# A change to a kernel

A Trainium2 kernel in raw Bass. Each change is traced through the code before it is run; then its result is given, and at the end why.

## The inputs

The reference program's inputs, by name, type and shape:

~~~text
x: float32 [32, 64, 128]
ctx_1024: float32 [32, 1601, 128]
L0_xattn_qkv_w: float32 [384, 128]
L0_xattn_qkv_b: float32 [384]
L0_xattn_sa_out_w: float32 [128, 128]
L0_xattn_sa_out_b: float32 [128]
L0_xattn_in_proj_w: float32 [384, 128]
L0_xattn_in_proj_b: float32 [384]
L0_xattn_mha_out_w: float32 [128, 128]
L0_xattn_mha_out_b: float32 [128]
L0_xattn_lin1_w: float32 [512, 128]
L0_xattn_lin1_b: float32 [512]
L0_xattn_lin2_w: float32 [128, 512]
L0_xattn_lin2_b: float32 [128]
L0_xattn_ln1_g: float32 [128]
L0_xattn_ln1_b: float32 [128]
L0_xattn_ln2_g: float32 [128]
L0_xattn_ln2_b: float32 [128]
L0_xattn_ln3_g: float32 [128]
L0_xattn_ln3_b: float32 [128]
L0_attn_wq: float32 [128, 128]
L0_attn_w_down: float32 [128, 64]
L0_attn_wk_up: float32 [64, 128]
L0_attn_wv_up: float32 [64, 128]
L0_attn_wo: float32 [128, 128]
L0_ffn_gate_weight: float32 [32, 128]
L0_ffn_e_score_correction_bias: float32 [32]
L0_ffn_experts_gate_up: float32 [32, 128, 128]
L0_ffn_experts_down: float32 [32, 128, 64]
L0_ffn_shared_gate_w: float32 [128, 128]
L0_ffn_shared_up_w: float32 [128, 128]
L0_ffn_shared_down_w: float32 [128, 128]
L1_xattn_W_Q: float32 [128, 128]
L1_xattn_b_Q: float32 [128]
L1_xattn_W_K: float32 [128, 128]
L1_xattn_b_K: float32 [128]
L1_xattn_W_V: float32 [128, 128]
L1_xattn_b_V: float32 [128]
L1_xattn_W_O: float32 [128, 128]
L1_xattn_b_O: float32 [128]
L1_attn_Wq: float32 [128, 128]
L1_attn_bq: float32 [128]
L1_attn_Wk: float32 [128, 128]
L1_attn_bk: float32 [128]
L1_attn_Wv: float32 [128, 128]
L1_attn_bv: float32 [128]
L1_attn_Wo: float32 [128, 128]
L1_attn_bo: float32 [128]
L1_attn_Ws1: float32 [128, 64]
L1_attn_bs1: float32 [64]
L1_attn_Ws2: float32 [64, 1]
L1_attn_bs2: float32 [1]
L1_ffn_W_in: float32 [2040, 128]
L1_ffn_b_in: float32 [2040]
L1_ffn_W_out: float32 [128, 2040]
~~~

## The kernel

This version passes the check below. Parts that the changes do not touch are left out, as marked.

~~~python
from contextlib import ExitStack
import numpy as np
import concourse.bass as bass
from concourse import mybir
ALU = mybir.AluOpType
ACT = mybir.ActivationFunctionType
AX = mybir.AxisListType
F32 = mybir.dt.float32
BF16 = mybir.dt.bfloat16
B, S, D, NK = 32, 64, 128, 1601
N = B * S
CH = 512
NC = N // CH
EPS = 1e-5
MASKED = -1e30
E, EI, TOPK, NG, TOPG = 32, 64, 6, 8, 4
GS = E // NG
ROUTE_SCALE = 2.5
# ... lines 19 to 21 left out
RAW = 96
ROWS = 98
# ... lines 24 to 27 left out
SLOTS = 4
# ... lines 29 to 139 left out
def kernel_body(nc, xT, ctxT, wpack, bpack, experts, picks, trees, outT):
    ctx = ExitStack()
    with ctx:
# ... lines 143 to 145 left out
        def sem(name):
            if name not in sems:
                sems[name] = ctx.enter_context(nc.semaphore(name))
            return sems[name]
        ps = ctx.enter_context(nc.psum_tensor("ps", [128, 8, 512], F32))
# ... lines 151 to 153 left out
        T = sb("T", [128, N], F32)
        ABO = sb("ABO", [128, 8192], F32)
        A = ABO[:, 0:N]
        Bt = ABO[:, N:2 * N]
        C = sb("C", [128, N], F32)
        QS = sb("QS", [128, 4, N], BF16)
        HL = sb("HL", [128, 2, N], BF16)
        HLQ = ABO[:, 2 * N:3 * N].bitcast(BF16).rearrange("p (a n) -> p a n", a=2)
        CT = sb("CT", [128, 2, NK], F32)
        KST = sb("KST", [128, 3, 4, NK], BF16)
        KSA = KST[:, :, :, :].rearrange("p a g k -> p (a g k)")[:, 0:4 * N].rearrange("p (g n) -> p g n", g=4)
        V = sb("V", [128, 2, len(KTILES), 144], F32)
        QW = sb("QW", [128, 8, 8 * S], BF16)
        HM = sb("HM", [128, 2], BF16)
        Pb = sb("Pb", [128, 4, 1024], F32)
        BV = sb("BV", [128, 4], F32)
        MX = sb("MX", [128, 2, 32], F32)
        MG = sb("MG", [128, 2, 8], F32)
        MH = sb("MH", [128, 2, 16, 2], BF16)
# ... lines 173 to 178 left out
        def w(name, a=0, b=None, rows=128):
            o, n = W_AT[name]
            return W[0:rows, o + a:o + (n if b is None else b)]
        def wb(name, rows=128):
            o, n = B_AT[name]
            return WB[0:rows, o:o + n]
# ... lines 185 to 187 left out
        def ck(t, c):
            return t[:, c * CH:(c + 1) * CH]
# ... lines 190 to 193 left out
        def spread(role, eng, call, c, ready):
            spread_s = sem("spread")
            if role == "pe":
                eng.wait_ge(*ready)
                for i in range(4):
                    mm = nc.tensor.matmul(hi_bank(c)[:, i * 128:(i + 1) * 128],
                                          COL[:, 4 * c + i:4 * c + i + 1].broadcast_to([128, 128]), w("ident"),
                                          start=True, stop=True)
                mm.then_inc(spread_s, 1)
            return spread_s, NC * call + 1
        def layernorm(role, eng, call, src, dst, ready, gain=None, shift=None, banks_ready=None):
# ... lines 205 to 213 left out
            def pe_variance(c):
                eng.wait_ge(sq_s, n + c + 1)
                for i in range(4):
                    t = 4 * c + i
                    mm = nc.tensor.matmul(hi_bank(c)[:, i:i + 1], C[:, t * 128:(t + 1) * 128], w("mean", 0, 1),
                                          start=True, stop=True)
                mm.then_inc(var_s, 1)
            def pe_spread(c):
                spread(role, eng, rows, c, (rc_s, n + c + 1))
            def act_square(c):
                eng.wait_ge(mean_s, n + c + 1)
                nc.scalar.activation(ck(C, c), lo_bank(c), ACT.Square).then_inc(sq_s, 1)
# ... lines 226 to 237 left out
            def dve_scale(c):
                eng.wait_ge(xc_s, n + c + 1)
                eng.wait_ge(sem("spread"), first + c)
                if gain is None:
                    nc.vector.tensor_tensor(ck(dst, c), ck(dst, c), hi_bank(c), ALU.mult).then_inc(out_s, 1)
                else:
                    nc.vector.scalar_tensor_tensor(ck(dst, c), ck(dst, c), bias(gain), hi_bank(c),
                                                   ALU.mult, ALU.mult).then_inc(scaled_s, 1)
# ... lines 246 to 294 left out
        def split_halves(role, eng, call, done, stacked, kind, by_act=()):
            stacked_s = sem(f"halves_{kind}")
            parts, order = (HLQ, (0, 0, 1)) if kind == "q" else (HL, (0, 1, 0))
            if role == "sp" or role == "act" and by_act:
                eng.wait_ge(done[0], done[1] + NC - 1)
                for g in by_act if role == "act" else [g for g in range(4) if g not in by_act]:
                    for h in range(2):
# ... lines 302 to 307 left out
                        eng.dma_start(stacked[row + 34:row + 50, g, :], parts[c0:c0 + 16, order[2], :]).then_inc(stacked_s, 16)
            return stacked_s, (call + 1) * 16 * 16
        def project_split(role, eng, call, weights, bname, ready, parts, bank=lo_bank):
            pe_s, hi_s, lo_s = sem("proj_sum"), sem("proj_hi"), sem("proj_lo")
            n = call * NC
            for c in range(NC):
                if role == "pe":
                    eng.wait_ge(ready[0], ready[1] + c)
                    nc.tensor.matmul(bank(c), weights, ck(T, c), start=True, stop=True).then_inc(pe_s, 1)
# ... lines 317 to 320 left out
                if role == "dve":
                    eng.wait_ge(hi_s, n + c + 1)
                    nc.vector.scalar_tensor_tensor(ck(parts[:, 1, :], c), bank(c), bias(bname), ck(parts[:, 0, :], c),
                                                   ALU.add, ALU.subtract).then_inc(lo_s, 1)
            return lo_s, n + 1
        def load_context(role, eng, att, item):
            if role == "sp":
                eng.dma_start(CT[:, item, :], ctxT[item]).then_inc(sem(f"cross_ctx{item}"), 16)
        def cross_attention(role, eng, att, part, bname, inputs_ready=None, banks_ready=None):
# ... lines 330 to 342 left out
            SUM = att.sum_bank
# ... lines 344 to 364 left out
            def unit(b, x):
                return b * NE + x
# ... lines 367 to 369 left out
            def buffer(b, x):
# ... lines 371 to 379 left out
            def pe_values(b, j):
                job = (b, "V", j)
                banks_free(job)
                for i, tile in enumerate(att.vjobs[j]):
                    k0, n = att.tiles[tile]
                    mm = nc.tensor.matmul(heads_out(work(job)[0:n, i * D:(i + 1) * D]), context(b)[:, k0:k0 + n],
                                          heads(w(f"{t}_v")), start=True, stop=True)
                mm.then_inc(filled, 1)
            def heads_out(x):
                return x.rearrange("p (h e) -> p h e", e=att.d)
            def pe_maxima(b, j):
# ... lines 391 to 396 left out
                if att.halved:
                    for h in range(2):
                        mm = nc.tensor.matmul(work(job)[:, h, 0:n], QW[half[h], b % 3, g * 128:(g + 1) * 128],
                                              KST[half[h], b % 3, g, c0:c0 + n], start=True, stop=True,
                                              tile_position=(64 * h, 0))
                else:
                    mm = nc.tensor.matmul(work(job)[:, 0:n], QW[0:RAW, b % 3, g * 128:(g + 1) * 128],
                                          KST[0:RAW, b % 3, g, c0:c0 + n], start=True, stop=True)
                mm.then_inc(filled, 1)
            def pe_shift_rows(b, j):
# ... lines 407 to 410 left out
                for g in range(4):
                    for h in range(2) if att.halved else (None,):
                        unit_at, row = (g, 96) if h is None else (2 * g + h, 32 + 64 * h)
                        mm = nc.tensor.matmul(work(job)[row:row + 2, g * 128:(g + 1) * 128], MH[:, b % 2, unit_at, :],
                                              wb("ident16"), start=True, stop=True, tile_position=(0, row))
                mm.then_inc(filled, 1)
            def pe_scores(b, x):
# ... lines 418 to 424 left out
                for ti, tile in enumerate(att.exps[x]):
                    k0, n = att.tiles[tile]
                    for g in range(4):
                        if att.halved:
                            for h in range(2):
                                mm = nc.tensor.matmul(out[0:n, h, g * 128:(g + 1) * 128], KST[half[h], b % 3, g, k0:k0 + n],
                                                      QW[half[h], b % 3, g * 128:(g + 1) * 128], start=True, stop=True,
                                                      tile_position=(64 * h, 0))
                        else:
                            mm = nc.tensor.matmul(out[0:n, ti, g * 128:(g + 1) * 128], KST[0:ROWS, b % 3, g, k0:k0 + n],
                                                  QW[0:ROWS, b % 3, g * 128:(g + 1) * 128], start=True, stop=True)
                mm.then_inc(scores, 1)
            def pe_product(b, x):
# ... lines 438 to 443 left out
                eng.wait_ge(exps, units + unit(b, x) + 1)
                for ti, tile in enumerate(att.exps[x]):
                    _, n = att.tiles[tile]
                    for r, quad, h0, nh, v0, oc in att.groups:
                        m = nh * (att.d + 1)
                        mm = nc.tensor.matmul(
# ... lines 450 to 453 left out
                mm.then_inc(pv, 1)
            def pe_value_bias():
                for r, quad, h0, nh, v0, oc in att.groups:
                    m = nh * (att.d + 1)
                    mm = nc.tensor.matmul(ps[32 * quad:32 * quad + m, SUM, r:r + 1], w(f"{t}_vb", v0, v0 + m),
                                          w("mean", 0, 1), start=True, stop=True, skip_group_check=True,
                                          tile_position=(0, 32 * quad))
                mm.then_inc(bv_rows, 1)
            def pe_value_bias_out():
                eng.wait_ge(bv_cols, past + 1)
                for r in range(2):
                    mm = nc.tensor.matmul(ps[:, SUM, 8:9], w(f"{t}_o", r * D, (r + 1) * D), BV[:, r:r + 1],
                                          start=(r == 0), stop=(r == 1))
                mm.then_inc(bv_out, 1)
            def act_exp(b, x):
                n = att.tiles[att.exps[x][0]][1]
                banks = len(att.exps[x]) * att.W // 512
                if unit(b, x) >= 4:
                    eng.wait_ge(pv, units + unit(b, x) - 3)
                eng.wait_ge(scores, units + unit(b, x) + 1)
# ... lines 474 to 483 left out
            def act_values(b, j):
# ... lines 485 to 490 left out
                nc.scalar.activation(
                    V[0:n, b % 2, ts[0]:ts[0] + len(ts), 0:att.NV].rearrange("p t (h e) -> p t h e", h=att.H)[:, :, :, 0:att.d],
                    work(job)[0:n, 0:len(ts) * D].rearrange("p (t h e) -> p t h e", t=len(ts), h=att.H),
                    ACT.Copy).then_inc(freed["act"], 1)
            def act_output(b):
                eng.wait_ge(pv, units + (b + 1) * NE)
                nc.scalar.activation(Oall[:, b, :], ps[:, SUM, 0:att.NO], ACT.Copy).then_inc(oev, 1)
            def act_shift_rows(b):
# ... lines 499 to 501 left out
                nc.scalar.activation(QW[row:row + 2, b % 3, :], work(job)[row:row + 2, :], ACT.Copy).then_inc(freed["act"], 1)
            def dve_keys_low(b, j):
# ... lines 504 to 506 left out
                nc.vector.scalar_tensor_tensor(keys(b)[:, 1, c0:c0 + n], work(job)[:, 0:n], bias(f"bk{t[-1]}"),
                                               keys(b)[:, 0, c0:c0 + n], ALU.add, ALU.subtract).then_inc(freed["dve"], 1)
# ... lines 509 to 522 left out
            def dve_shift(b):
# ... lines 524 to 533 left out
                nc.vector.scalar_tensor_tensor(MH[:, b % 2, 0:att.units, 0], top, -2.0, top, ALU.mult, ALU.add).then_inc(mx, 1)
                eng.wait_ge(mx, 2 * items + 2 * b + 2)
                nc.vector.scalar_tensor_tensor(MH[:, b % 2, 0:att.units, 1], top, -1.0, MH[:, b % 2, 0:att.units, 0],
                                               ALU.mult, ALU.subtract).then_inc(negm, 1)
# ... lines 538 to 541 left out
            def pool_queries(b):
# ... lines 543 to 548 left out
                nc.gpsimd.tensor_tensor(
                    QW[0:rows, b % 3, :].rearrange("p (g h q) -> p g h q", g=4, h=2),
                    QS[0:rows, :, b * S:(b + 1) * S].unsqueeze(2).broadcast_to([rows, 4, 2, S]),
                    mask.unsqueeze(1).unsqueeze(3).broadcast_to([rows, 4, 2, S]), ALU.mult).then_inc(qbuilt, 1)
# ... lines 553 to 682 left out
        def self_attention(role, eng, att, q_stacked, k_stacked, src, banks_ready):
# ... lines 684 to 725 left out
            def pe_maxima(p):
# ... lines 727 to 729 left out
                for u in range(2):
                    for g in range(4):
                        for h in range(2):
                            mm = nc.tensor.matmul(work(("M", p, h))[:, (u * 4 + g) * S:(u * 4 + g + 1) * S],
# ... lines 734 to 736 left out
                mm.then_inc(filled, 2)
            def pe_shift_rows(p):
                eng.wait_ge(negm, before + p + 1)
                for u in range(2):
                    bank_free(("R", p, u))
                    for g in range(4):
                        for h in range(2):
                            row = 32 + 64 * h
                            mm = nc.tensor.matmul(work(("R", p, u))[row:row + 2, g * 128:(g + 1) * 128],
                                                  MH[:, p % 2, h * 8 + u * 4 + g, :], wb("ident16"),
                                                  start=True, stop=True, tile_position=(0, row))
                    mm.then_inc(filled, 1)
            def pe_scores(p):
# ... lines 750 to 754 left out
                for g in range(4):
                    for u in range(2):
                        for h in range(2):
                            mm = nc.tensor.matmul(
# ... lines 759 to 761 left out
                mm.then_inc(scores, 1)
            def pe_product(p):
# ... lines 764 to 769 left out
                for r, quad, h0, nh, v0, oc in att.groups:
                    m = nh * (att.d + 1)
                    for u in range(2):
                        mm = nc.tensor.matmul(
# ... lines 774 to 776 left out
                mm.then_inc(pv, 1)
# ... lines 778 to 789 left out
            def act_output(p):
                eng.wait_ge(pv, before + p + 1)
                nc.scalar.activation(Oall[:, 2 * p:2 * p + 2, :], ps[:, 2:4, 0:att.NO], ACT.Copy).then_inc(oev, 1)
# ... lines 793 to 806 left out
            def dve_shift(p):
# ... lines 808 to 812 left out
                nc.vector.scalar_tensor_tensor(MH[:, p % 2, :, 0], top, -2.0, top, ALU.mult, ALU.add).then_inc(mx, 1)
                eng.wait_ge(mx, before + p + 1)
                nc.vector.scalar_tensor_tensor(MH[:, p % 2, :, 1], top, -1.0, MH[:, p % 2, :, 0],
                                               ALU.mult, ALU.subtract).then_inc(negm, 1)
# ... lines 817 to 888 left out
        def attention_out(role, eng, att, call, wname, den, bname, dst, residual):
# ... lines 890 to 892 left out
            outputs = (sem("cross_oev"), B * (1 + (att is XA1))) if att.cross else (sem("self_oev"), B // 2 * (1 + (att is SA1)))
# ... lines 894 to 906 left out
            def bank(r, c):
# ... lines 908 to 912 left out
            for c in range(NC):
# ... lines 914 to 920 left out
                if role == "dve":
                    done = 0
                    for r in range(2):
                        for h in range(1, att.blocks[r]):
# ... lines 925 to 928 left out
                            nc.vector.scalar_tensor_tensor(
                                by_item(sel(r, c)), block(r, h, c), W[:, ms + 4 * r + h:ms + 4 * r + h + 1],
                                by_item(sel(r, c)), ALU.mult, ALU.add).then_inc(sel_s, 1)
                            done += 1
                if role == "pe":
# ... lines 934 to 936 left out
                    for r in range(2):
                        mm = nc.tensor.matmul(ps[32 * c:32 * c + 32, 4, :], w(den, r * 32, r * 32 + 32), sel(r, c),
                                              start=(r == 0), stop=(r == 1), tile_position=(0, 32 * c))
                    mm.then_inc(den_s, 1)
# ... lines 941 to 943 left out
            if role == "act":
                eng.wait_ge(rec_s, call + 1)
                for c in range(NC):
                    nc.scalar.activation(own(c), REC, ACT.Copy, scale=W[:, quad + c:quad + c + 1]).then_inc(own_s, 1)
# ... lines 948 to 954 left out
            for c in range(NC):
                if role == "pe":
                    if c + 1 < NC:
                        spread_heads(c + 1)
                    for r in range(2):
                        eng.wait_ge(on_s, 2 * (n + c) + r + 1)
                        mm = nc.tensor.matmul(lo_bank(c), w(wname, r * D, (r + 1) * D), sel(r, c),
                                              start=(r == 0), stop=(r == 1))
                    mm.then_inc(pe_s, 1)
            for c in range(NC + 1):
                if role == "dve" and c < NC:
                    for r in range(2):
                        eng.wait_ge(spread_s, 2 * (n + c) + r + 1)
                        nc.vector.tensor_tensor(sel(r, c), sel(r, c), bank(r, c), ALU.mult).then_inc(on_s, 1)
                if role == "dve" and c > 0:
                    p = c - 1
                    eng.wait_ge(pe_s, n + p + 1)
                    if bname is None:
                        ins = nc.vector.tensor_tensor(ck(dst, p), lo_bank(p), ck(residual, p), ALU.add)
                    else:
                        shift = BV[:, 2:3] if att.cross else bias(bname)
                        ins = nc.vector.scalar_tensor_tensor(ck(dst, p), lo_bank(p), shift, ck(residual, p),
                                                             ALU.add, ALU.add)
                    ins.then_inc(out_s, 1)
            return out_s, n + 1
        def diagonal_attention(role, eng, ready):
# ... lines 981 to 983 left out
            for c in range(NC):
# ... lines 985 to 991 left out
                if role == "dve":
                    eng.wait_ge(s["qev"], c + 1)
                    eng.wait_ge(s["k"], c + 1)
                    nc.vector.scalar_tensor_tensor(ck(A, c), hi_bank(c), bias("c_bk"), ck(A, c),
                                                   ALU.add, ALU.mult).then_inc(s["prod"], 1)
            for c in range(NC):
                if role == "pe":
                    eng.wait_ge(s["prod"], c + 1)
                    nc.tensor.matmul(lo_bank(c), w("c_v"), ck(T, c), start=True, stop=True).then_inc(s["v"], 1)
                    for i in range(4):
                        t = 4 * c + i
                        mm = nc.tensor.matmul(hi_bank(c // 2 * 2)[:, t % 8:t % 8 + 1], A[:, t * 128:(t + 1) * 128],
                                              w("ones", 0, 1), start=True, stop=True)
                    if c % 2:
                        mm.then_inc(s["s"], 1)
# ... lines 1007 to 1009 left out
            for h in range(2):
                cols = slice(8 * h, 8 * h + 8)
                if role == "dve":
# ... lines 1013 to 1016 left out
                    nc.vector.scalar_tensor_tensor(COL[:, cols], hi_bank(2 * h)[:, 0:8], root, DEV[:, cols],
                                                   ALU.mult, ALU.subtract).then_inc(s["rel"], 1)
# ... lines 1019 to 1021 left out
            for h in range(2):
                cols = slice(8 * h, 8 * h + 8)
                if role == "dve":
# ... lines 1025 to 1027 left out
                    nc.vector.tensor_tensor(COL[:, cols], COL[:, cols], DEV[:, cols], ALU.mult).then_inc(s["p"], 1)
            for c in range(NC):
                spread_s, first = spread(role, eng, 1, c, (s["p"], c // 2 + 1))
            for c in range(NC):
                if role == "dve":
                    eng.wait_ge(s["vev"], c + 1)
                    eng.wait_ge(spread_s, first + c)
                    nc.vector.tensor_tensor(ck(A, c), ck(Bt, c), hi_bank(c), ALU.mult).then_inc(s["an"], 1)
# ... lines 1036 to 1083 left out
        def rotary(role, eng, call, wname, rows, srcT, ready, parts, sums):
# ... lines 1085 to 1088 left out
            for c in range(NC):
                if role == "pe":
# ... lines 1091 to 1093 left out
                    nc.tensor.matmul(lo_bank(c), w(wname, 0, D, rows=rows), srcT[0:rows, c * CH:(c + 1) * CH],
                                     start=True, stop=True)
                    nc.tensor.matmul(hi_bank(c), w(wname, D, 2 * D, rows=rows), srcT[0:rows, c * CH:(c + 1) * CH],
                                     start=True, stop=True).then_inc(s["pe"], 1)
                if role == "dve":
                    def tab(k):
                        return W[:, o + k * S:o + (k + 1) * S].unsqueeze(1).broadcast_to([128, nb, S])
                    eng.wait_ge(s["pe"], n + c + 1)
                    nc.vector.tensor_tensor(ck(sums, c).rearrange("p (b q) -> p b q", b=nb),
                                            lo_bank(c).rearrange("p (b q) -> p b q", b=nb), tab(0), ALU.mult
                                            ).then_inc(s["cos"], 1)
                    nc.vector.tensor_tensor(ck(Bt, c).rearrange("p (b q) -> p b q", b=nb),
                                            hi_bank(c).rearrange("p (b q) -> p b q", b=nb), tab(1), ALU.mult
# ... lines 1107 to 1110 left out
                if role == "act":
                    eng.wait_ge(s["rot"], n + c + 1)
                    nc.scalar.activation(ck(parts[:, 0, :], c), ck(sums, c), ACT.Copy).then_inc(s["hi"], 1)
                if role == "pool":
                    eng.wait_ge(s["hi"], n + c + 1)
                    nc.gpsimd.tensor_tensor(ck(parts[:, 1, :], c), ck(sums, c), ck(parts[:, 0, :], c),
                                            ALU.subtract).then_inc(s["lo"], 1)
            return s["lo"], n + 1
        def moe_stage(role, eng, ready):
            s = {k: sem(f"moe_{k}") for k in ("logit", "score", "chain", "parts", "turned", "weights", "gu", "gate",
                                             "hid", "mid", "down", "out", "xhi", "xlo", "whi", "wlo")}
            NT = N // 128
            at = [0]
            def area(n):
                at[0] += n
                return ABO[:, at[0] - n:at[0]]
            SC = area(NT * E).rearrange("p (t e) -> p t e", t=NT)
            SFC = area(NT * E).rearrange("p (t e) -> p t e", t=NT)
            GSC = area(NT * 12).rearrange("p (t e) -> p t e", t=NT)
            GM8 = area(NT * 8).rearrange("p (t e) -> p t e", t=NT)
            GR = area(NT * 12).rearrange("p (t e) -> p t e", t=NT)
            GM = area(NT * 8).rearrange("p (t e) -> p t e", t=NT)
            MK = area(NT * 34).rearrange("p (t e) -> p t e", t=NT)
            MK8 = area(NT * 8).rearrange("p (t e) -> p t e", t=NT)
# ... lines 1135 to 1145 stand in the diff
                for t in range(NT):
                    mm = nc.tensor.matmul(ps[:, 0, t * E:(t + 1) * E], T[:, t * 128:(t + 1) * 128], w("gate"),
                                          start=True, stop=True)
                mm.then_inc(s["logit"], 1)
            if role == "act":
                eng.wait_ge(s["logit"], 1)
                nc.scalar.activation(SC, ps[:, 0, :].rearrange("p (t e) -> p t e", t=NT), ACT.Sigmoid
                                     ).then_inc(s["score"], 1)
                for c in range(NC):
                    eng.wait_ge(ready[0], ready[1] + c)
                    nc.scalar.activation(ck(XP[:, 0, :], c), ck(T, c), ACT.Copy).then_inc(s["xhi"], 1)
            if role == "pool":
                for c in range(NC):
                    eng.wait_ge(s["xhi"], c + 1)
                    nc.gpsimd.tensor_tensor(ck(XP[:, 1, :], c), ck(T, c), ck(XP[:, 0, :], c), ALU.subtract
                                            ).then_inc(s["xlo"], 1)
            if role == "dve":
                n = [0]
                def link(ins, wait=True):
                    n[0] += 1
                    ins.then_inc(s["chain"], 1)
                    if wait:
                        eng.wait_ge(s["chain"], n[0])
                eng.wait_ge(s["score"], 1)
                link(nc.vector.tensor_tensor(SFC, SC, w("gate_b").unsqueeze(1).broadcast_to([128, NT, E]), ALU.add))
                link(nc.vector.memset(GSC[:, :, NG:12], BIG))
                link(nc.vector.memset(MK[:, :, E:34], BIG))
                link(nc.vector.reduce_max(GSC[:, :, 0:NG], SFC.rearrange("p t (g s) -> p t g s", g=NG), AX.X))
                for t in range(NT):
                    link(nc.vector.max(GM8[:, t, :], GSC[:, t, :]), t == NT - 1)
                for t in range(NT):
                    link(nc.vector.match_replace(GR[:, t, :], GM8[:, t, :], GSC[:, t, :], -BIG), t == NT - 1)
                link(nc.vector.tensor_scalar(GM, GR[:, :, 0:NG], -BIG, None, ALU.is_equal))
                link(nc.vector.tensor_tensor(MK[:, :, 0:E].rearrange("p t (g s) -> p t g s", g=NG),
                                             SFC.rearrange("p t (g s) -> p t g s", g=NG),
                                             GM.unsqueeze(3).broadcast_to([128, NT, NG, GS]), ALU.mult))
                link(nc.vector.tensor_scalar(MK[:, :, 0:E], MK[:, :, 0:E], 0.0, None, ALU.add))
                for t in range(NT):
                    link(nc.vector.max(MK8[:, t, :], MK[:, t, :]), t == NT - 1)
                for t in range(NT):
                    link(nc.vector.match_replace(MR[:, t, :], MK8[:, t, :], MK[:, t, :], -BIG), t == NT - 1)
                link(nc.vector.tensor_scalar(MR[:, :, 0:E], MR[:, :, 0:E], -BIG, None, ALU.is_equal))
                link(nc.vector.tensor_tensor(TW, SC, MR[:, :, 0:E], ALU.mult))
                link(nc.vector.reduce_sum(SM, TW, AX.X))
# ... lines 1190 to 1205 stand in the diff
                return CT[:, item_slot // 2, (item_slot % 2 * 3 + k) * D:(item_slot % 2 * 3 + k + 1) * D]
            def unit(sweep, item, cc):
                return (item + sweep * NI) * 2 + cc
# ... lines 1209 to 1219 stand in the diff
                    mm = nc.tensor.matmul(ps[:, 4 + cc, :], ew(slot, 1), x, start=True, stop=True)
                else:
                    if cc == 0:
# ... lines 1223 to 1236 stand in the diff
            def pe_item(sweep, item, slot, prev, prev_slot):
                for cc in range(2):
                    up(sweep, item, slot, cc)
                    down(sweep, prev, prev_slot, cc)
            def raw(slot):
                return CT[:, slot // 2, slot % 2 * 3 * D:(slot % 2 * 3 + 2) * D]
            def act_parts(sweep, item, slot):
                if not isinstance(item, int) or item > SLOTS:
# ... lines 1245 to 1251 stand in the diff
                eng.sem_inc(sem("pool_settled"), 1)
                nc.gpsimd.tensor_tensor(WP[:, slot, 1, :], raw(slot), WP[:, slot, 0, :], ALU.subtract
                                        ).then_inc(s["wlo"], 1)
            def act_item(sweep, item):
                for cc in range(2):
# ... lines 1257 to 1263 stand in the diff
                    if sweep or not (isinstance(item, int) and item == 0):
                        eng.wait_ge(s["down"], unit(sweep, item, cc) - 1)
# ... lines 1266 to 1282 stand in the diff
                if role == "pe":
                    up(sweep, 0, None, 0)
# ... lines 1285 to 1294 stand in the diff
                    with eng.Fori(1, NI // SLOTS) as i:
                        for k in range(SLOTS):
                            pe_item(sweep, i * SLOTS + (k + 1), k, i * SLOTS + k, (k - 1) % SLOTS)
                    for cc in range(2):
                        down(sweep, NI - 1, SLOTS - 1, cc, last=True)
                if role == "act":
                    act_parts(sweep, 1, 0)
                    act_item(sweep, 0)
                    for k in range(SLOTS):
                        act_parts(sweep, k + 2, (k + 1) % SLOTS)
                        act_item(sweep, k + 1)
                    with eng.Fori(1, NI // SLOTS - 1) as i:
                        for k in range(SLOTS):
                            act_parts(sweep, i * SLOTS + (k + 2), (k + 1) % SLOTS)
                            act_item(sweep, i * SLOTS + (k + 1))
                    for k in range(SLOTS):
                        if k < SLOTS - 1:
                            act_parts(sweep, NI - SLOTS + k + 1, k + 1)
                        act_item(sweep, NI - SLOTS + k)
                if role == "pool":
                    with eng.Fori(0, NI // SLOTS) as i:
                        for k in range(SLOTS):
                            pool_parts(sweep, i * SLOTS + (k + 1), k)
# ... lines 1318 to 1335 stand in the diff
            loads = [sem(f"moe_load{i}") for i in range(SLOTS)]
            loads_before = 2 * (E // 2) // SLOTS * 32
            WOFF = (0, INNER, NODES, NODES + D, NODES + 2 * D)
            TCOLS = WOFF[4] + 2
            tree_c = B_AT["tree"][0]
            def tw(slot, k, rows=128, cols=128):
                o = slot % 2 * TCOLS + WOFF[k]
                return CT[0:rows, slot // 2, o:o + cols]
            def unit(sweep, tree, cc):
                return (tree + sweep * TREES) * 2 + cc
            def logits(sweep, tree, slot, cc):
                if cc == 0:
                    eng.wait_ge(loads[slot], loads_before + sweep * 16 * TREES // SLOTS + (tree - slot) * (16 // SLOTS) + 16)
                x = ck(T, 2 * sweep + cc)
                nc.tensor.matmul(ps[0:INNER, 2 + cc, :], tw(slot, 0, cols=INNER), x, start=True, stop=True)
                nc.tensor.matmul(ps[:, 4 + cc, :], tw(slot, 1), x, start=True, stop=True).then_inc(s["log"], 1)
            def paths(sweep, tree, cc):
                eng.wait_ge(s["dec"], unit(sweep, tree, cc) + 1)
                nc.tensor.matmul(ps[0:INNER, 6, :], WB[0:INNER, tree_c:tree_c + INNER], DEC[0:INNER, cc, :],
                                 start=True, stop=True)
                nc.tensor.matmul(ps[:, 7, :], WB[0:INNER, tree_c + INNER:tree_c + NODES], DEC[0:INNER, cc, :],
                                 start=True, stop=True).then_inc(s["path"], 1)
            def down(sweep, tree, slot, cc, first=False, last=False):
                eng.wait_ge(s["msk"], (unit(sweep, tree, cc) + 1) * 2)
                if first and sweep:
                    eng.wait_ge(s["out"], cc + 1)
                nc.tensor.matmul(ps[:, cc, :], tw(slot, 2, rows=INNER), Pb[0:INNER, cc, 0:CH], start=first, stop=False)
                nc.tensor.matmul(ps[:, cc, :], tw(slot, 3), Pb[:, cc, CH:2 * CH], start=False, stop=last
                                 ).then_inc(s["down"], 1)
            def pe_tree(sweep, tree, slot, first=False, last=False):
                logits(sweep, tree, slot, 0)
                if not first:
                    down(sweep, tree - 1, (slot - 1) % SLOTS, 1, first=(isinstance(tree, int) and tree == 1))
                paths(sweep, tree, 0)
                logits(sweep, tree, slot, 1)
                down(sweep, tree, slot, 0, first=(isinstance(tree, int) and tree == 0), last=last)
# ... lines 1372 to 1375 left out
            def act_tree(sweep, tree, slot):
                for cc in range(2):
                    n = unit(sweep, tree, cc)
                    eng.wait_ge(s["log"], n + 1)
                    if sweep or not (isinstance(tree, int) and tree == 0):
                        eng.wait_ge(s["down"], n - 1)
                    nc.scalar.activation(Pb[0:INNER, cc, 0:CH], ps[0:INNER, 2 + cc, :], ACT.Silu,
# ... lines 1383 to 1385 left out
            def dve_tree(sweep, tree, slot):
                for cc in range(2):
# ... lines 1388 to 1392 left out
                    for k, rows, thr in ((0, INNER, "thr0"), (1, 128, "thr1")):
                        h = Pb[0:rows, cc, k * CH:(k + 1) * CH]
                        nc.vector.scalar_tensor_tensor(h, ps[0:rows, 6 + k, :], bias(thr, rows), h, ALU.is_ge,
                                                       ALU.mult).then_inc(s["msk"], 1)
            def sp_tree(sweep, tree, slot):
                if sweep or tree >= SLOTS:
                    eng.wait_ge(s["down"], unit(sweep, tree, 0) - 2 * SLOTS + 2)
                eng.dma_start(CT[:, slot // 2, slot % 2 * TCOLS:(slot % 2 + 1) * TCOLS], trees[tree]
                              ).then_inc(loads[slot], 16)
# ... lines 1402 to 1406 left out
            for sweep in range(2):
# ... lines 1408 to 1414 left out
                if role == "dve":
                    for tree in range(TREES):
                        dve_tree(sweep, tree, tree % SLOTS)
                    for cc in range(2):
                        eng.wait_ge(s["down"], unit(sweep, TREES - 1, cc) + 1)
# ... lines 1420 to 1432 left out
        def choice_stage(role, eng, ready):
# ... lines 1434 to 1458 left out
            if role == "dve":
# ... lines 1460 to 1468 left out
                nc.vector.tensor_scalar(NSB[:, 1, :], cur, 0.0, MASKED, ALU.is_ge, ALU.mult).then_inc(s["not"], 1)
            return ready
        def program(role, eng):
# ... lines 1472 to 1503 left out
            if role == "sp":
                eng.wait_ge(sem("cross_scores"), B * XA0.NE)
                for stacked, line in ((KSA, "krow"), (QS, "qrow")):
                    for row in (HALF, 64 + HALF):
                        eng.dma_start(stacked[row:row + 1, :, :].rearrange("a g (b q) -> a (g b) q", b=B),
                                      wb(line, rows=1).unsqueeze(1).broadcast_to([1, 4 * B, S])).then_inc(sem("mask_rows"), 16)
# ... lines 1510 to 1521 left out
            if role == "pe":
                for c in range(NC):
                    eng.wait_ge(s[0], s[1] + c)
                    nc.tensor.matmul(lo_bank(c)[0:64, :], w("down"), ck(T, c), start=True, stop=True).then_inc(lat_pe, 1)
            if role == "act":
                for c in range(NC):
                    eng.wait_ge(lat_pe, c + 1)
                    nc.scalar.activation(C[0:64, c * CH:(c + 1) * CH], lo_bank(c)[0:64, :], ACT.Copy).then_inc(lat, 1)
# ... lines 1530 to 1555 left out
            k_lo = project_split(role, eng, 3, w("sa1_k"), "s_bk", (sem("ln_out"), 7 * NC + 1), HL, hi_bank)
# ... lines 1557 to 1623 left out
def kernel(**inputs):
# ... lines 1625 to 1701 left out
    picks = np.zeros((E // 2, 2 * E, D), ml_dtypes.bfloat16)
# ... lines 1703 to 1765 left out
~~~

## The check

Each version is built for the chip and then run in the instruction-level simulator with its race detector on. The run must end, and the outputs must be finite and agree with the reference within bounds. A version can fail by a data race, a semaphore race, a deadlock, NaN or inf, wrong values, a read of memory that it has not written, or a refusal by the build. The simulator fills memory that was never written with NaN and refuses most reads of bytes that still belong to an earlier tile. The race detector takes semaphore waits and drains, with what follows from them, as order. Queue order serves between TensorE's matmuls and transposes, except in the row-tile case below; on another engine it does not order a compute instruction's write after an earlier compute instruction's read, whatever the distance. It also counts as data races, when nothing orders them, two engines on one PSUM bank and 32-partition quadrant, reads included; two matmuls from different row tiles of one tiling mode into one bank and quadrant; and two Pool instructions in which different Q7 cores both read or both write the same 16 partitions, the cores being counted from each operand's start partition. A wait on an engine's compute instruction covers its earlier compute instructions. Most reads of SBUF or PSUM bytes last written under another tensor's name are refused, padding included.

## Change 1, to the kernel above

~~~diff
--- before.py
+++ after.py
@@ -1135,11 +1135,12 @@
             MR = area(NT * 34).rearrange("p (t e) -> p t e", t=NT)
             TW = area(NT * E).rearrange("p (t e) -> p t e", t=NT)
             SM = area(NT)
-            CBS = area(NT * E).bitcast(BF16).rearrange("p (t e) -> p t e", t=NT)
-            CTT = HL[0:2 * E, 0, :]
+            BYE = C[0:E, :]
+            RW = Pb[:, 2:4, :]
             assert at[0] <= 2 * N
             XP = HLQ
             WP = ABO[:, 3 * N:3 * N + SLOTS * 2 * D].bitcast(BF16).rearrange("p (s a n) -> p s a n", s=SLOTS, a=2)
+            turned_banks = (6, 7, 0, 1)
             if role == "pe":
                 for c in range(NC):
                     eng.wait_ge(ready[0], ready[1] + c)
@@ -1190,16 +1191,14 @@
                 link(nc.vector.tensor_scalar(SM, SM, 1e-20, None, ALU.add))
                 link(nc.vector.reciprocal(SM, SM))
                 link(nc.vector.tensor_tensor(TW, TW, SM.unsqueeze(2).broadcast_to([128, NT, E]), ALU.mult))
-                link(nc.vector.tensor_scalar(TW, TW, ROUTE_SCALE, None, ALU.mult))
-                link(nc.vector.tensor_copy(CBS[:, :, 0:E], TW))
-                nc.vector.tensor_tensor(CBS[:, :, E:2 * E], TW, CBS[:, :, 0:E], ALU.subtract).then_inc(s["parts"], 1)
+                nc.vector.tensor_scalar(TW, TW, ROUTE_SCALE, None, ALU.mult).then_inc(s["parts"], 1)
             if role == "act":
-                eng.wait_ge(s["turned"], 1)
-                for i in range(2):
-                    nc.scalar.activation(CTT[:, i * 1024:(i + 1) * 1024], ps[0:2 * E, 6 + i, :].bitcast(BF16), ACT.Copy
-                                         ).then_inc(s["weights"], 1)
+                for i, bank in enumerate(turned_banks):
+                    eng.wait_ge(s["turned"], i + 1)
+                    nc.scalar.activation(ck(BYE, i), ps[0:E, bank, :], ACT.Copy).then_inc(s["weights"], 1)
             NI = E // 2 + 1
             loads = [sem(f"moe_load{i}") for i in range(SLOTS)]
+            spreads = [sem(f"moe_weights{i}") for i in range(2)]
             def ew(item_slot, k):
                 if item_slot is None:
                     return w("shared", k * D, (k + 1) * D)
@@ -1209,11 +1208,10 @@
             def up(sweep, item, slot, cc):
                 x = ck(T, 2 * sweep + cc)
                 if cc == 0 and slot is not None:
-                    eng.wait_ge(loads[slot], (sweep * (NI - 1) * 32 // SLOTS) + ((item - 1 - slot) * (32 // SLOTS)) + 32)
+                    eng.wait_ge(loads[slot], (sweep * (NI - 1) * 16 // SLOTS) + ((item - 1 - slot) * (16 // SLOTS)) + 16)
                 if sweep or not (isinstance(item, int) and item == 0):
                     eng.wait_ge(s["hid"], unit(sweep, item, cc) - 1)
                 if not sweep and slot == 0 and isinstance(item, int) and cc == 0:
-                    eng.wait_ge(s["weights"], 2)
                     eng.wait_ge(s["xlo"], NC)
                 if slot is None:
                     nc.tensor.matmul(ps[:, 2 + cc, :], ew(slot, 0), x, start=True, stop=True)
@@ -1223,14 +1221,14 @@
                         eng.wait_ge(s["wlo"], sweep * (NI - 1) + item)
                     for k in range(2):
                         for i, (a, b) in enumerate(((0, 0), (1, 0), (0, 1))):
-                            nc.tensor.matmul(ps[:, 2 + 2 * k + cc, :], WP[:, slot, a, k * D:(k + 1) * D],
-                                             ck(XP[:, b, :], 2 * sweep + cc), start=(i == 0), stop=(i == 2))
-                    mm = nc.tensor.matmul(ps[:, 6 + cc, :], HL[0:2 * E, 1, slot * 128:(slot + 1) * 128],
-                                          ck(CTT, 2 * sweep + cc), start=True, stop=True)
+                            mm = nc.tensor.matmul(ps[:, 2 + 2 * k + cc, :], WP[:, slot, a, k * D:(k + 1) * D],
+                                                  ck(XP[:, b, :], 2 * sweep + cc), start=(i == 0), stop=(i == 2))
                 mm.then_inc(s["gu"], 1)
             def down(sweep, item, slot, cc, last=False):
                 if slot is None and sweep:
                     eng.wait_ge(s["out"], cc + 1)
+                if slot is None and not sweep:
+                    eng.wait_ge(s["weights"], NC)
                 eng.wait_ge(s["hid"], unit(sweep, item, cc) + 1)
                 nc.tensor.matmul(ps[:, cc, :], ew(slot, 2), Pb[:, 1, cc * CH:(cc + 1) * CH],
                                  start=(slot is None), stop=last).then_inc(s["down"], 1)
@@ -1245,7 +1243,7 @@
                     eng.wait_ge(s["down"], unit(sweep, item, 0) - 2 * SLOTS + 2)
                 elif sweep:
                     eng.wait_ge(s["down"], unit(sweep, item, 0) - 2 * SLOTS)
-                eng.wait_ge(loads[slot], (sweep * (NI - 1) * 32 // SLOTS) + ((item - 1 - slot) * (32 // SLOTS)) + 32)
+                eng.wait_ge(loads[slot], (sweep * (NI - 1) * 16 // SLOTS) + ((item - 1 - slot) * (16 // SLOTS)) + 16)
                 nc.scalar.activation(WP[:, slot, 0, :], raw(slot), ACT.Copy).then_inc(s["whi"], 1)
             def pool_parts(sweep, item, slot):
                 eng.wait_ge(s["whi"], sweep * (NI - 1) + item)
@@ -1257,7 +1255,7 @@
                     eng.wait_ge(s["gu"], unit(sweep, item, cc) + 1)
                     nc.scalar.activation(Pb[:, 0, cc * CH:(cc + 1) * CH], ps[:, 2 + cc, :], ACT.Silu
                                          ).then_inc(s["gate"], 1)
-            def dve_item(sweep, item, shared=False):
+            def dve_item(sweep, item, shared=False, buffer=None):
                 for cc in range(2):
                     h = Pb[:, 1, cc * CH:(cc + 1) * CH]
                     eng.wait_ge(s["gate"], unit(sweep, item, cc) + 1)
@@ -1266,17 +1264,28 @@
                     ins = nc.vector.tensor_tensor(h, ps[:, 4 + cc, :], Pb[:, 0, cc * CH:(cc + 1) * CH], ALU.mult)
                     if not shared:
                         ins.then_inc(s["mid"], 1)
+                        if cc == 0:
+                            eng.wait_ge(spreads[buffer], (sweep * (NI - 1) + item - 1 - buffer) * 16 + 32)
                         eng.wait_ge(s["mid"], unit(sweep, item, cc) + 1 - 2 * (sweep + 1))
-                        ins = nc.vector.tensor_tensor(h, h, ps[:, 6 + cc, :], ALU.mult)
+                        ins = nc.vector.tensor_tensor(h, h, RW[:, buffer, cc * CH:(cc + 1) * CH], ALU.mult)
                     ins.then_inc(s["hid"], 1)
-            def sp_item(sweep, item, slot):
-                if not isinstance(item, int):
-                    eng.wait_ge(s["down"], unit(sweep, item, 0) - 2 * SLOTS + 2)
-                elif sweep:
-                    eng.wait_ge(s["down"], unit(sweep, item, 0) - 2 * SLOTS)
+            def sp_experts(sweep, item):
+                slot = (item - 1) % SLOTS
+                if sweep or item > SLOTS:
+                    eng.wait_ge(s["down"], unit(sweep, item, 0) - 2 * SLOTS + (2 if item > SLOTS else 0))
                 eng.dma_start(CT[:, slot // 2, slot % 2 * 3 * D:(slot % 2 + 1) * 3 * D], experts[item - 1]
                               ).then_inc(loads[slot], 16)
-                eng.dma_start(HL[0:2 * E, 1, slot * 128:(slot + 1) * 128], picks[item - 1]).then_inc(loads[slot], 16)
+            def sp_weights(sweep, item):
+                buffer = (item - 1) % 2
+                if item > 2:
+                    eng.wait_ge(s["hid"], unit(sweep, item - 2, 1) + 1)
+                elif sweep:
+                    eng.wait_ge(s["hid"], unit(0, NI - 2 + item - 1, 1) + 1)
+                for k in range(2):
+                    e = 2 * (item - 1) + k
+                    eng.dma_start(RW[64 * k:64 * k + 64, buffer, :],
+                                  BYE[e:e + 1, sweep * 1024:(sweep + 1) * 1024].unsqueeze(1).broadcast_to([1, 64, 1024])
+                                  ).then_inc(spreads[buffer], 16)
             if role == "sp":
                 eng.wait_ge(ready[0], ready[1])
             for sweep in range(2):
@@ -1285,10 +1294,11 @@
                     up(sweep, 0, None, 1)
                     if sweep == 0:
                         eng.wait_ge(s["parts"], 1)
-                        for t in range(NT):
-                            tr = nc.tensor.transpose(ps[0:2 * E, 6 + t // 8, :].bitcast(BF16)[:, t % 8 * 128:(t % 8 + 1) * 128],
-                                                     CBS[:, t, :], wb("ident16"))
-                        tr.then_inc(s["turned"], 1)
+                        for i, bank in enumerate(turned_banks):
+                            for t in range(4):
+                                tr = nc.tensor.matmul(ps[0:E, bank, t * 128:(t + 1) * 128], TW[:, 4 * i + t, :], w("ident"),
+                                                      start=True, stop=True)
+                            tr.then_inc(s["turned"], 1)
                     pe_item(sweep, 1, 0, 0, None)
                     for k in range(1, SLOTS):
                         pe_item(sweep, k + 1, k, k, k - 1)
@@ -1318,18 +1328,21 @@
                 if role == "dve":
                     dve_item(sweep, 0, shared=True)
                     with eng.Fori(0, NI // 2) as i:
-                        dve_item(sweep, i * 2 + 1)
-                        dve_item(sweep, i * 2 + 2)
+                        dve_item(sweep, i * 2 + 1, buffer=0)
+                        dve_item(sweep, i * 2 + 2, buffer=1)
                     for cc in range(2):
                         eng.wait_ge(s["down"], unit(sweep, NI - 1, cc) + 1)
                         x = ck(X, 2 * sweep + cc)
                         nc.vector.tensor_tensor(x, x, ps[:, cc, :], ALU.add).then_inc(s["out"], 1)
                 if role == "sp":
-                    for k in range(SLOTS):
-                        sp_item(sweep, k + 1, k)
-                    with eng.Fori(1, NI // SLOTS) as i:
-                        for k in range(SLOTS):
-                            sp_item(sweep, i * SLOTS + (k + 1), k)
+                    for item in range(1, SLOTS + 1):
+                        sp_experts(sweep, item)
+                    if not sweep:
+                        eng.wait_ge(s["weights"], NC)
+                    for item in range(1, NI):
+                        sp_weights(sweep, item)
+                        if item > 2 and item + 2 < NI:
+                            sp_experts(sweep, item + 2)
             return s["out"], 1
         def tree_stage(role, eng, ready):
             s = {k: sem(f"tree_{k}") for k in ("log", "dec", "acts", "path", "msk", "down", "out")}
~~~

### Trace

1. The hunks in order.
- Hunk 1 drops CBS and CTT. It adds `BYE = C[0:E, :]`, `RW = Pb[:, 2:4, :]` and `turned_banks = (6, 7, 0, 1)`.
- Hunk 2 ends the DVE chain at TW, incrementing `parts`. ACT now copies four banks into BYE, waiting on `turned` 1 to 4. New semaphores `moe_weights0/1` appear as `spreads`.
- Hunk 3 alters `up`: the load wait steps by 16 instead of 32, the `weights` wait goes, and the picks matmul into banks 6 and 7 goes. `down` of the shared item gains a wait on `weights` ≥ NC.
- Hunk 4 makes the `act_parts` load wait step by 16.
- Hunk 5 has `dve_item` multiply by RW after a `spreads` wait. `sp_item` splits into `sp_experts` (one DMA, 16 on `loads[slot]`) and `sp_weights` (two DMAs, 16 each on `spreads[buffer]`).
- Hunk 6 replaces the bf16 transposes with fp32 matmuls against `w("ident")`.
- Hunk 7 has DVE pass `buffer` and re-sequences SP. The header of `tree_stage` follows as context only.

2. New names. Is BYE written before it is read? ACT writes `ck(BYE, i)` for i = 0..3, which covers all 2048 columns of rows 0 to 31. SP waits `s["weights"], NC` before the first `sp_weights`, so all four are in. Earlier PE and DVE use of C precedes `parts`, by their queues and waits as far as printed, and ACT waits `turned`, which follows `parts`. RW is 128 x 2 x 1024 fp32 in Pb slices 2 and 3; the MoE stage otherwise uses `Pb[:, 0, ...]` and `Pb[:, 1, ...]`. No overlap.

3. The turn. TW[:, t, :] is [128, 32] stationary and ident is [128, 128] moving, so the output is [32, 128] at ps[0:E, bank, t*128...], with all operands fp32 and 512 columns filling one bank. Each matmul has start=True on its own columns and nothing accumulates, so the cleared bits that the Trainium skill's PSUM page describes do no harm. Bank 0 held the gate logits. ACT's Sigmoid read them and raised `score`, DVE waited on it, and PE waits `parts`. That closes bank 0 before the turn.

4. Do banks 0 and 1 collide afterwards? ACT reads them, raising `weights` to 4. The first later write is `down` of the shared item, which executes `eng.wait_ge(s["weights"], NC)` in sweep 0. Banks 6 and 7 have no later writer in the stage, since the picks matmul is gone. While ACT copies bank 6, PE writes bank 7; different banks are safe by that same page.

5. Could ACT stall PE in a ring? PE runs `up(0)` twice, then waits `parts`, turns, and goes to `up(1)`, which waits `hid` ≥ unit(0,1,0)-1 = 1. ACT finishes the copies, runs `act_parts(1)`, then `act_item(0)`. DVE then raises `hid`. No step of ACT waits on `up(1)` there, so no ring exists.

6. Counts on `spreads`. Item 1, buffer 0: wait 0*16+32 = 32, two DMAs give 32. Item 3: 2*16+32 = 64, agreeing. Item 16, buffer 1: (15-1)*16+32 = 256, and eight items x 32 = 256. Sweep 1, item 1: 16*16+32 = 288 = 256+32. The buffer is refilled for item 3 after `hid` ≥ unit(0,1,1)+1 = 4, which is item 1's last read. Sweep 1, item 1 waits unit(0,15,1)+1 = 32, and item 15 is buffer 0's last user. The waits hold full counts with no DMA of the next fill in flight.

7. Counts on `down` in `sp_experts`. Item 5: 10-8+2 = 4, so items 0 and 1 are done and slot 0 is free. Sweep 1, item 1: 36-8 = 28, which is item 13's last unit (27) plus one. Sweep 1, item 5: 44-8+2 = 38, covering units 36 and 37. SP's order weights 3, experts 5, weights 4 is not circular: experts 5 needs `down` of item 1, which PE issues in `pe_item` of item 2, needing `hid` only up to item 1, and item 2's `loads` and `wlo`, which rest on an experts DMA that SP issued earlier.

8. Counts on `loads` inside the stage. Item 1: 16. Item 5: 4*(16//4)+16 = 32. Sweep 1, item 1: 16*16//4+16 = 80, and four sweep-0 items per slot give 64 plus 16. These agree. At the end each slot stands at 2*16//4*16 = 128.

9. Who else reads these semaphores? `tree_stage` takes `loads = [sem(f"moe_load{i}") for i in range(SLOTS)]`, and `sem` returns the same object by name. Its base is `loads_before = 2 * (E // 2) // SLOTS * 32` = 2*16//4*32 = 256. Before the change each item raised its slot by 32 (experts plus picks), so 256 was the true total. The diff leaves this line alone, while step 8 gives 128.

10. Following it. `logits(0, 0, 0, 0)` waits `loads[0]` ≥ 256+0+0+16 = 272. SP issues trees 0 to 3 without a wait, raising each slot to 144. Tree 4 meets `if sweep or tree >= SLOTS` and waits `s["down"]` ≥ 8-8+2 = 2. `down` is raised by PE after `logits` and `paths` of tree 0. PE stands at 272 against 144, and SP stands at `down` 2 against 0. No other printed increment touches `moe_load0`. ACT, DVE and the rest wait on PE's `log` and `down`. Nothing moves again.

11. Remaining places. The source `BYE[e:e+1, ...].unsqueeze(1).broadcast_to([1, 64, 1024])` is one partition with a zero-step repeat, which the Trainium skill's DMA page allows for a source. The destination is [64, 1024] from partition 0 or 64, so the element counts match; whether the builder demands equal ranks is not shown. In `dve_item`, the second multiply still follows a `mid` wait. `picks` is merely unused.

12. Weighing. The MoE stage itself traces clean in order, counts and values. The stale `loads_before` is certain on every schedule and closes a cycle between PE and SP at the first tree. A refusal over the broadcast DMA's shape is a small possibility. The forecast is a hang at the start of the tree stage.

Verdict before the run: it deadlocks (chance of passing: 3 in 100).

### Result

The version deadlocked.

~~~text
DeadlockException: Deadlock detected!
simulate(): machine quiescent with 56 timeline(s) still parked — deadlock:
  core 0 I-22335: parked on SemWait { wait: SyncWait { sync_type: semaphore, id: 205, ant_name: Some("moe_load0"), wait_mode: sem_ge_imm, wait_value: Some(272), wait_reg: None }, receive_overhead_ns: 29 }
  core 0 I-27178: parked on SemWait { wait: SyncWait { sync_type: semaphore, id: 224, ant_name: Some("tree_acts"), wait_mode: sem_ge_imm, wait_value: Some(1), wait_reg: None }, receive_overhead_ns: 7 }
[cut]
~~~

## Trying a fix

Steps 8 to 10 found this fault. The message's wait on moe_load0 for 272 is the 256 of `loads_before` plus 16, while the counter stands at 144; tree_acts at 1 is a follower behind the PE. The base must become 128, which is 16 per item. The rest of the message is cut.

~~~diff
--- before.py
+++ after.py
@@ -1348,5 +1348,5 @@
             s = {k: sem(f"tree_{k}") for k in ("log", "dec", "acts", "path", "msk", "down", "out")}
             loads = [sem(f"moe_load{i}") for i in range(SLOTS)]
-            loads_before = 2 * (E // 2) // SLOTS * 32
+            loads_before = 2 * (E // 2) // SLOTS * 16
             WOFF = (0, INNER, NODES, NODES + D, NODES + 2 * D)
             TCOLS = WOFF[4] + 2
~~~

Each slot ends the expert stage at 8 times 16 = 128, so tree 0 waits for 144, which its own DMA supplies; later trees add 16 each. The other waits on these semaphores already step by 16. What remains is a fault that the hang hid, such as wrong routing values. The trace found none, but left-out lines of the tree stage limit certainty. Chance of passing: 77 in 100.

The patched version passed the check.

The run confirms the base of 128: no wait was left unmet, no race was reported and the values agreed in the simulator; the patched version was not run on a chip. The patch cures the fault, since the first tree's wait now equals what its own load completes. It adds no wait and gives up neither an overlap nor a part of the change. The printed lines show no other place to mend.

## Why change 1 failed

The deciding rule comes from the code and the message: a `wait_ge` never passes when the increments that would bring the semaphore to its value are missing or themselves wait behind it. Before the change the picks DMA into the same slot's semaphore supplied the other half of each item's increments, so the base in `tree_stage` was true. A chip would hang too (not run): the Trainium skill's page on debugging hangs names unsatisfiable semaphore waits as a cause.

The trace in hindsight. The forecast was right, by the true cause. Step 9 decided it, with step 8's total: it saw that the tree stage fetches the same semaphores by name. Step 10 turned that into the value that the message prints.

Two details slip: step 1 numbers seven hunks where the diff has nine, and step 10 has the other engines wait on `log` and `down` while the message also shows a wait on `tree_acts`. The recount agrees on `spreads` (32, 64, 256, 288), on `down` (4, 28, 38) and on `hid` (4, 32).

Step 2's "as far as printed" on earlier uses of C leans on left-out lines, as does step 10's position of SP, whose loop in the tree stage is not printed. The build ran and the patched version passed, which settles step 11's doubt about the broadcast shape for this check.

To carry over. When a change removes or moves an increment of a named semaphore, look up every place that fetches that name, later stages included, and recompute each base constant from the new number of increments.
